# A change to a kernel

A Trainium2 kernel in raw Bass. Each change is traced through the code before it is run; then its result is given, and at the end why.

## The inputs

From the reference program:

~~~python
kernel_name = 'mk_seq_preln_d1_jaxref_r8_18ed53'
~~~

The reference program's inputs, by name, type and shape:

~~~text
L0_attn_x: float32 [4, 512, 128]
L0_attn_W_kqv: float32 [128, 384]
L0_attn_m: float32 [16, 1, 1]
L0_ffn_Wqkv: float32 [6, 128, 3072]
L0_ffn_q_scale: float32 [6, 64]
L0_ffn_k_scale: float32 [6, 64]
L0_ffn_Wo: float32 [6, 1024, 128]
L0_ffn_ln_g: float32 [6, 128]
L0_ffn_ln_b: float32 [6, 128]
L0_ffn_W1: float32 [6, 128, 682]
L0_ffn_b1: float32 [6, 682]
L0_ffn_W2: float32 [6, 341, 128]
L0_ffn_b2: float32 [6, 128]
~~~

## The kernel

This version passes the check below. Parts that the changes do not touch are left out, as marked.

~~~python
from contextlib import ExitStack
import numpy as np
import concourse.bass as bass
from concourse import mybir
F32 = mybir.dt.float32
F32R = mybir.dt.float32r
BF16 = mybir.dt.bfloat16
ALU = mybir.AluOpType
ACT = mybir.ActivationFunctionType
AX_X = mybir.AxisListType.X
P = 128
SEQS, TOK, D = 4, 512, 128
CHUNKS = TOK // P
HEADS = 16
GLOBAL_DIM = D // HEADS
GROUP = 4
SLOT = P // GROUP
MAX_ROW = 3 * GLOBAL_DIM + 4
GROUPS = SEQS * GROUP
# ... lines 20 to 22 left out
DEPTH = 6
DIM_HEAD = 64
INNER = HEADS * DIM_HEAD
PAIRS = INNER // P
WINDOW = 32
BLOCKS = TOK // WINDOW
QK_SCALE = 8.0
FFN = int(D * 4 * 2 / 3)
FFN_TILES = [(j * P, min(P, FFN - j * P)) for j in range(-(-FFN // P))]
NF = len(FFN_TILES)
BODIES = DEPTH * SEQS
HALVES = 2 * BODIES
LN_EPS = 1e-5
MASKED = -1e30
NORM_SHIFT = 20
# ... lines 38 to 43 stand in the diff
    t = np.arange(TOK, dtype=np.float32)
    freqs = t[:, None] * inv_freq[None, :]
    freqs = np.concatenate([freqs, freqs], -1)
    base = ((half + np.float32(0.4 * DIM_HEAD)) / np.float32(1.4 * DIM_HEAD)).astype(np.float32)
    power = ((t - TOK // 2) / np.float32(WINDOW // 2)).astype(np.float32)
    scale = base[None, :] ** power[:, None]
    scale = np.concatenate([scale, scale], -1).astype(np.float32)
    sign = np.where(np.arange(DIM_HEAD) < DIM_HEAD // 2, -1.0, 1.0).astype(np.float32)
# ... lines 52 to 58 stand in the diff
def shape_constants():
    i = np.arange(P)[:, None]
    causal = np.where(np.arange(P)[None, :] <= i, 0.0, MASKED)
    part = np.arange(P)
# ... lines 63 to 85 left out
    mean = np.full((P, P), 1.0 / D, np.float32)
# ... lines 87 to 89 left out
    squares = np.concatenate([eye, mean, in_head, in_pair], 1)
# ... lines 91 to 101 left out
    cols = np.stack([to_q * low_q, low_k, to_q * (real - 2 * low_q), real - 2 * low_k, q_m_hi, q_m_lo,
                     -1.0 * k_m_hi, -1.0 * k_m_lo,
                     np.full(P, LN_EPS), np.full(P, 2.0 ** -64), np.full(P, 0.5 * NORM_SHIFT * np.log(2.0)),
                     np.zeros(P)], 1).astype(np.float32)
# ... lines 106 to 108 left out
def build_program(nc, x, w_kqv, m, w_qkv, q_scale, k_scale, w_o, ln_g, ln_b, w_1, b_1, w_2, b_2,
                  rotary, masks, blocks, wide, out):
    with ExitStack() as ctx:
        def sb(name, shape, dt=F32):
            return ctx.enter_context(nc.sbuf_tensor(name, shape, dt))
        def sem(name):
            return ctx.enter_context(nc.semaphore(name))
        ring = [ctx.enter_context(nc.psum_tensor(f"ring{i}", [P, 2, 512], F32)) for i in range(3)]
# ... lines 117 to 128 left out
        in_head, in_pair = (wide_sb[:, 2 * P + i * SLOT:2 * P + (i + 1) * SLOT] for i in range(2))
        q_pos = wide_sb[:, SQUARES:SQUARES + TOK]
        k_pos = wide_sb[:, SQUARES + TOK:SQUARES + 2 * TOK]
        def const(i, rows=P):
# ... lines 133 to 139 stand in the diff
        x_tok = sb("x_tok", [P, SEQS * CHUNKS, D])
        state = sb("state", [P, SEQS * TOK])
        w_hi = sb("w_hi", [P, 2, PAIRS, P], F32R)
        w_lo = sb("w_lo", [P, 2, PAIRS, P], F32R)
# ... lines 144 to 148 left out
        w2_sb = sb("w2_sb", [P, NF, D])
        xs_parts = sb("xs_parts", [P, 4, TOK], F32R)
        x_flat = x_tok[:].rearrange("p c d -> p (c d)")
# ... lines 152 to 172 stand in the diff
        sq_f = y_f = gates[:, 1, :]
# ... lines 174 to 184 stand in the diff
        m_lo = sq_flat[:, 0:GROUP]
        m_cols = sq_flat[:, 16:16 + 4 * GROUP]
# ... lines 187 to 200 stand in the diff
            "p (i r q) -> p i r q", i=3, r=GROUP)
        ka = [w1_hi[:, 0:TOK], w1_lo[:, 0:TOK], y_hi, y_lo]
        x_rows = nc.dram_tensor("x_rows", (P, SEQS * TOK), F32, kind="Internal").ap()
        r_rows = nc.dram_tensor("r_rows", (2, 8, TOK), F32, kind="Internal").ap()
# ... lines 205 to 211 left out
        s_par = sem("params_loaded")
# ... lines 213 to 215 left out
        s_w = sem("qk_split")
        s_wv = sem("v_weights_loaded")
        s_xst = sem("x_stored")
# ... lines 219 to 221 left out
        v0 = sem("dve_setup")
        s_wo = sem("wo_loaded")
        s_w1 = sem("w1_loaded")
        s_w1s = sem("w1_split")
        s_w2 = sem("w2_loaded")
        s_traw = sem("tables_loaded")
        s_tab = sem("tables_scaled")
# ... lines 229 to 251 left out
        a_inv = sem("g_sums_inverted")
        a_oe = sem("g_heads_normed")
# ... lines 254 to 267 stand in the diff
        s_r = sem("rnorm")
        s_rd = sem("rnorm_stored")
        s_rb = sem("rnorm_spread")
        s_fin = sem("qk_final")
        s_v = sem("v_projected")
        s_ve = sem("v_out")
        s_cp = sem("qk_out")
        s_s = sem("rounded_scores")
        s_mx = sem("max_ready")
        s_tm = sem("max_turned")
        s_nm = sem("max_rows_ready")
        s_st = sem("turned_scores")
# ... lines 280 to 286 left out
        s_oe = sem("attended_out")
        s_nrm = sem("o_feat_ready")
        f_wo = sem("f_wo")
# ... lines 290 to 303 left out
        f_w2 = sem("f_w2")
# ... lines 305 to 318 left out
        PLACE = {step: at for at, step in enumerate(RING)}
# ... lines 320 to 331 left out
        TURNS = turn_order()
# ... lines 333 to 336 left out
        HALF = D // 2
        def some(value):
            return not (isinstance(value, int) and value <= 0)
# ... lines 340 to 343 left out
        def _(sp):
# ... lines 345 to 354 left out
            def load_pair(l, pair):
                sp.dma_start(w_raw[:, pair % 2, :, :],
                             w_qkv[l, :, :].rearrange("d (t n) -> d t n", t=3)[:, 0:2, pair * P:(pair + 1) * P]
                             ).then_inc(s_raw[pair % 2], 16)
            def load_values(l, a):
                at = 2 * INNER + a * INNER // 2
                sp.dma_start(wv_sb[:, 4 * a:4 * a + 4, :],
                             w_qkv[l, :, at:at + INNER // 2].rearrange("d (p n) -> d p n", p=4)).then_inc(s_wv, 16)
            def load_tables(l, par):
                sp.dma_start(tab_sb[:, par * 4 * TOK:(par + 1) * 4 * TOK], rotary.rearrange("p i t -> p (i t)")
                             ).then_inc(s_traw, 16)
            def load_wo(l):
                sp.dma_start(wo_sb[:], w_o[l, :, :].rearrange("(a p) n -> p a n", p=P)).then_inc(s_wo, 16)
            def load_w1(l, par):
                sp.dma_start(tab_sb[:, par * 4 * TOK:par * 4 * TOK + 2 * FFN], w_1[l, :, :]).then_inc(s_w1, 16)
            def load_w2(l):
                sp.dma_start(w2_sb[:, 0:NF - 1, :], w_2[l, 0:(NF - 1) * P, :].rearrange("(a p) n -> p a n", p=P)
                             ).then_inc(s_w2, 16)
                sp.dma_start(w2_sb[0:FFN_TILES[-1][1], NF - 1, :], w_2[l, (NF - 1) * P:FFN, :]).then_inc(s_w2, 16)
            def shifted_input(g, s):
                if some(g - 1):
                    sp.wait_ge(s_v, PAIRS * (g - 1))
# ... lines 377 to 401 stand in the diff
                if some(n - 1):
                    sp.wait_ge(s_ib, 32 * (n - 1))
                sp.dma_start(inv_rows[a, :, :], inv_sums[0:P:8, :]).then_inc(s_id, 16)
            def spread_inverses(n, a):
                if some(n):
                    sp.wait_ge(s_nrm, 2 * n)
                sp.wait_ge(s_id, 16 * (n + 1))
                for h in range(2):
                    sp.dma_start(inv_all[DIM_HEAD * h:DIM_HEAD * (h + 1), :, :, :].rearrange("p a b t -> p (a b) t"),
                                 inv_rows[a, 8 * h:8 * h + 8, :].partition_broadcast(DIM_HEAD)).then_inc(s_ib, 16)
            def body(l, s, par, first, last):
                g = SEQS * l + s
                l_next = l + 1 if s == SEQS - 1 and not last else None
# ... lines 415 to 453 stand in the diff
            load_tables(0, 0)
            load_values(0, 0)
            load_values(0, 1)
            for pair in range(PAIRS):
                if pair >= 2:
                    sp.wait_ge(s_w, pair - 1)
                load_pair(0, pair)
            with nc.allow_non_contiguous_dma("per-feature parameters, once"):
                for i, src in enumerate((q_scale, k_scale)):
                    cols = src.rearrange("l d -> d l")
# ... lines 464 to 471 stand in the diff
                    for j, (at, n) in enumerate(FFN_TILES):
                        sp.dma_start(b1_sb[0:n, k * NF + j, :], b_1[:, off + at:off + at + n].rearrange("l d -> d l")
                                     ).then_inc(s_par, 16)
            load_wo(0)
            load_w2(0)
            load_w1(0, 1)
# ... lines 478 to 496 stand in the diff
                for c in range(CHUNKS):
                    i = s * CHUNKS + c
# ... lines 499 to 505 stand in the diff
            pool.memset(m_col[:], 0.0).then_inc(s_zero, 1)
            def split_pair(l, pair):
                pool.wait_ge(s_raw[pair % 2], 16 * (PAIRS // 2 * l + pair // 2 + 1))
                hi, lo = w_hi[:, :, pair, :], w_lo[:, :, pair, :]
                raw = w_raw[:, pair % 2, :, :].rearrange("p t (h a j) -> p t h a j", h=2, a=2)
                hi, lo = (part.rearrange("p t (h j a) -> p t h a j", h=2, a=2) for part in (hi, lo))
                for a in range(2):
                    one = pool.tensor_tensor(hi[:, :, :, a, :], raw[:, :, :, a, :],
                                             zero.unsqueeze(2).unsqueeze(3).to_broadcast([P, 2, 2, DIM_HEAD // 2]), ALU.add)
                one.then_inc(p_hi, 1)
                pool.wait_ge(p_hi, PAIRS * l + pair + 1)
                for a in range(2):
                    one = pool.tensor_tensor(lo[:, :, :, a, :], raw[:, :, :, a, :], hi[:, :, :, a, :].bitcast(F32),
# ... lines 519 to 528 stand in the diff
                for u in range(2):
                    dst = o_feat[:, 4 * a + 2 * u:4 * a + 2 * u + 2, :].rearrange("p g (q t) -> p g q t", q=2)
                    pool.tensor_tensor(dst, dst, inv_all[:, :, 2 * u:2 * u + 2, :].rearrange("p q g t -> p g q t"),
# ... lines 532 to 538 stand in the diff
                pool.wait_ge(s_xc, g + 1)
                pool.tensor_tensor(lo, raw, hi.bitcast(F32), ALU.subtract).then_inc(s_xs, 1)
            def split_w1(l, par):
                pool.wait_ge(s_w1, 16 * (l + 1))
                if some(l):
                    pool.wait_ge(f_h, 2 * NF * SEQS * l)
                raw = tab_sb[:, par * 4 * TOK:par * 4 * TOK + 2 * FFN]
                pool.tensor_tensor(w1_hi[:], raw, zero.to_broadcast([P, 2 * FFN]), ALU.add).then_inc(p_w1, 1)
                pool.wait_ge(p_w1, l + 1)
                pool.tensor_tensor(w1_lo[:], raw, w1_hi[:].bitcast(F32), ALU.subtract).then_inc(s_w1s, 1)
# ... lines 549 to 574 stand in the diff
                            scale_tables(l + 1, 1 - par)
            pool.wait_ge(s_const, 16 * CONST_LOADS)
            def split_group(g, k):
                j = 2 * g + k
                pool.wait_ge(a_hi, j + 1)
                pool.tensor_tensor(part_hi[:], part_hi[:], (add_q, add_k)[k][:, g % GROUP, :], ALU.add).then_inc(a_mix, 1)
# ... lines 581 to 585 left out
            pool.wait_ge(s_par, 16 * PARAM_LOADS)
# ... lines 587 to 603 left out
        def _(pe):
# ... lines 605 to 753 left out
            def project(g, a, par, i):
                m = 8 * g + 4 * a + i
                pair = 4 * a + i
                pe.wait_ge(s_w, PAIRS * (g // SEQS) + pair + 1)
                if pair == 0:
                    pe.wait_ge(s_xs, g + 1)
                if some(m):
                    pe.wait_ge(s_cos, m)
                xs = (xs_parts[:, 2 * par, :], xs_parts[:, 2 * par + 1, :])
                for k in range(2):
                    mm = three(bank[k][:], (w_hi[:, k, pair, :], w_lo[:, k, pair, :]), xs)
# ... lines 765 to 774 stand in the diff
                mm.then_inc(s_n2, 1)
            def value_tile(g, a, par, t):
                n = 2 * g + a
                if t == 0:
                    pe.wait_ge(s_wv, 16 * (2 * (g // SEQS) + a + 1))
                    if isinstance(n, int) and n == 1:
                        pe.wait_ge(s_ln, 2)
                    elif some(n - 1):
                        pe.wait_ge(s_lns, n - 1)
# ... lines 784 to 795 stand in the diff
                        mm = pe.matmul(N_BANK[SLOT * pair:SLOT * (pair + 1), j * P:(j + 1) * P],
                                       x_shift[:, par, at:at + WINDOW], wv_sb[:, 4 * a + pair, :], start=True, stop=True)
                mm.then_inc(s_v, 1)
            def max_scores(n, a, u):
                if u == 0:
                    pe.wait_ge(s_fin, 2 * n + 2)
                if some(n):
                    pe.wait_ge(s_oe, 2 * n - 1 + u)
                dst = ring[1 + u]
# ... lines 805 to 807 left out
                for pair in range(2):
                    for i in range(CHUNKS):
                        for c in range(4):
                            for h in range(2):
# ... lines 812 to 814 left out
                                at = pair * 2 * P + i * 2 * WINDOW
                                q0, k0 = 2 * WINDOW * w + 1, 2 * WINDOW * (w - 1) + 1 + 2 * skip
                                mm = pe.matmul(dst[SLOT * c:SLOT * (c + 1), h, at + skip:at + 2 * WINDOW],
                                               rot16[rows, a, 2 * u + pair, 0, q0:q0 + 2 * WINDOW - 1:2],
                                               rot16[rows, a, 2 * u + pair, 1, k0:k0 + 2 * (2 * WINDOW - skip) - 1:2],
                                               start=False, stop=(pair == 1 and i == CHUNKS - 1), skip_group_check=True)
                mm.then_inc(s_s, 1)
# ... lines 822 to 828 stand in the diff
                    mm = pe.matmul(N_BANK[MAX_ROWS:MAX_ROWS + 8, i * P:(i + 1) * P],
                                   neg_max[:, i:i + 29:CHUNKS], eye16, start=True, stop=True)
                mm.then_inc(s_tm, 1)
            def turned_scores(n, a, e):
                if e == 0:
                    pe.wait_ge(s_nm, n + 1)
                dst = ring[1 + e]
                for h in range(2):
                    pe.matmul(dst[:, h, :], pick[e][h], key_rows[0:MAX_ROWS + 8, :], start=True, stop=False,
                              skip_group_check=True)
                for j in range(e, BLOCKS, 2):
                    at, wide_ = WINDOW * j, queries(j, e)
                    for pair in range(GROUP):
                        for h in range(2):
                            rows = slice(DIM_HEAD * h, DIM_HEAD * (h + 1))
                            mm = pe.matmul(dst[SLOT * pair:SLOT * (pair + 1), h, at:at + wide_],
                                           rot[rows, a, pair, 1, at:at + WINDOW], rot[rows, a, pair, 0, at:at + wide_],
                                           start=False, stop=(j + 2 >= BLOCKS), skip_group_check=True)
                mm.then_inc(s_st, 1)
# ... lines 848 to 854 stand in the diff
                    for t in range(4):
                        q = (t % 2) * TOK // 2
                        mm = pe.matmul(N_BANK[SLOT * t:SLOT * (t + 1), 0:TOK // 2], in_pair,
                                       probs[:, e, t // 2, q:q + TOK // 2], start=(e == 0), stop=(e == 1))
                mm.then_inc(s_sm, 1)
            def attend_local(n, a, e):
                if e == 0:
                    pe.wait_ge(s_ve, 4 * (n + 1))
                for j in range(e, BLOCKS, 2):
                    at, wide_ = WINDOW * j, queries(j, e)
# ... lines 865 to 874 left out
            def ffn_parts(f):
# ... lines 876 to 906 left out
                def down():
                    pe.wait_ge(f_he, 2 * NF * (f + 1))
# ... lines 909 to 912 left out
                    mm.then_inc(f_w2, 1)
                return {"wo0": out_proj(0), "wo1": out_proj(1), "mean": mean, "var": var, "g0": up(0), "g1": up(1),
                        "g2": up(2), "v0": up(3), "v1": up(4), "v2": up(5), "down": down}
            def nothing():
                pass
            def body(g, par, new=True, old=True, last=False):
                mine = ffn_parts(g - 1) if new else {}
                late = ffn_parts(g - 2) if old else {}
                for a in range(2):
# ... lines 922 to 975 stand in the diff
            project(0, 0, 0, 1)
            value_tile(0, 0, 0, 1)
            norm2(0, 0)
# ... lines 979 to 989 left out
            late, mine = ffn_parts(BODIES - 2), ffn_parts(BODIES - 1)
# ... lines 991 to 1003 left out
        def _(act):
# ... lines 1005 to 1076 left out
                if grp == 1 and s > 0:
                    rstd_of("y", s - 1)
# ... lines 1079 to 1092 stand in the diff
                act.activation(r_norm[:], r_norm[:], ACT.Exp, bias=const(C_SHIFT), scale=-0.5).then_inc(s_r, 1)
            def value_out(n, a, t):
                act.wait_ge(s_v, 4 * n + t + 1)
                if t == 0 and some(n - 1):
                    act.wait_ge(s_o, n - 1)
                act.activation(v_sb[:, a, t * TOK:(t + 1) * TOK], N_BANK[:], ACT.Copy).then_inc(s_ve, 1)
            def max_rows(n):
                act.wait_ge(s_tm, n + 1)
                if some(n):
                    act.wait_ge(s_st, 2 * n)
                act.activation(key_rows[MAX_ROWS:MAX_ROWS + 8, :], N_BANK[MAX_ROWS:MAX_ROWS + 8, :], ACT.Copy
                               ).then_inc(s_nm, 1)
            def exps(n, e):
                act.wait_ge(s_st, 2 * n + e + 1)
                if e == 0 and some(n):
                    act.wait_ge(s_o, n)
                act.activation(probs[:, e, :, :], ring[1 + e][:], ACT.Exp).then_inc(s_e, 1)
# ... lines 1110 to 1139 left out
            def attended_out(n, g, a, u):
                if u == 0:
                    act.wait_ge(s_o, n + 1)
                    if a == 0 and some(g):
                        act.wait_ge(f_wo, g)
                act.activation(o_feat[:, 4 * a + 2 * u:4 * a + 2 * u + 2, :], ring[1 + u][:], ACT.Copy
                               ).then_inc(s_oe, 1)
            def nothing():
                pass
            def body(g, new=True, old=True, first=False, last=False):
                mine = ffn_parts(g - 1) if new else {}
                late = ffn_parts(g - 2) if old else {}
# ... lines 1152 to 1194 stand in the diff
                if i % 2 == 1:
                    rnorm(i // 2)
            body(0, new=False, old=False, first=True)
            body(1, old=False)
            for g in range(2, BODIES - 1):
                body(g)
            body(BODIES - 1, last=True)
# ... lines 1202 to 1208 stand in the diff
        @block.vector
        def _(dve):
            dve.memset(wq_pad[:], 0.0).then_inc(v0, 1)
            dve.memset(wk_pad[:], 0.0).then_inc(v0, 1)
            dve.wait_ge(s_const, 16 * CONST_LOADS)
            dve.wait_ge(v0, 2)
            dve.tensor_copy(blocks_flat, blocks_raw)
            dve.tensor_copy(mask_sb[:], mask_raw).then_inc(v0, 1)
            n = GLOBAL_DIM
            for w, at in ((wq_pad, P), (wk_pad, 0)):
                for k in range(3):
                    dst = w.rearrange("p (h r) -> p h r", r=SLOT)[:, :, k * n:(k + 1) * n]
                    dve.tensor_copy(dst, wkqv_sb[:, at:at + P].rearrange("p (h r) -> p h r", r=n)).then_inc(v0, 1)
# ... lines 1222 to 1322 left out
            def rope(g, a, i):
                n = 2 * g + a
                m = 4 * n + i
# ... lines 1326 to 1338 stand in the diff
                                  tab_sb[:, at:at + 2 * TOK], ALU.mult).then_inc(s_cos, 1)
            def final(n, a, c):
# ... lines 1341 to 1347 stand in the diff
                    dve.wait_ge(s_tm, n)
                dve.wait_ge(s_s, 2 * n + u + 1)
                dve.tensor_reduce(neg_max[:, 16 * u:16 * (u + 1)],
                                  ring[1 + u][:].rearrange("p h (g k) -> p (h g) k", k=2 * WINDOW),
                                  AX_X, ALU.max, negate=True).then_inc(s_mx, 1)
            def ffn_parts(f):
                l = f // SEQS
                at = (f % SEQS) * TOK
                def mid():
                    dve.wait_ge(f_wo, f + 1)
                    dve.tensor_tensor(x_mid[:], F_BANK[:], state[:, bass.ds(at, TOK)], ALU.add).then_inc(f_mid, 1)
# ... lines 1359 to 1362 left out
                def centre():
# ... lines 1364 to 1385 left out
                def residual():
                    dve.wait_ge(f_w2, f + 1)
                    dve.scalar_tensor_tensor(out=state[:, bass.ds(at, TOK)], in0=F_BANK[:],
                                             scalar=vecs[:, 2, bass.ds(l, 1)], in1=x_mid[:],
                                             op0=ALU.add, op1=ALU.add).then_inc(f_x, 1)
                return {"mid": mid, "centre": centre, "norm": norm, "p0": product(0), "p1": product(1),
                        "p2": product(2), "residual": residual}
            def nothing():
                pass
            def body(g, new=True, old=True, last=False):
                mine = ffn_parts(g - 1) if new else {}
                late = ffn_parts(g - 2) if old else {}
                for a in range(2):
# ... lines 1399 to 1427 stand in the diff
            dve.wait_ge(s_par, 16 * PARAM_LOADS)
            dve.wait_ge(a_state, SEQS)
            dve.wait_ge(s_xst, 16)
            dve.memset(x_shift[HALF:P, :, 0:1], 0.0).then_inc(f_x, 1)
# ... lines 1432 to 1439 left out
            late, mine = ffn_parts(BODIES - 2), ffn_parts(BODIES - 1)
# ... lines 1441 to 1467 left out
~~~

## The check

Each version is built for the chip and then run in the instruction-level simulator with its race detector on. The run must end, and the outputs must be finite and agree with the reference within bounds. A version can fail by a data race, a semaphore race, a deadlock, NaN or inf, wrong values, a read of memory that it has not written, or a refusal by the build. The simulator fills memory that was never written with NaN and refuses most reads of bytes that still belong to an earlier tile.

## Change 1, to the kernel above

~~~diff
--- before.py
+++ after.py
@@ -38,6 +38,7 @@
 NORM_CAP = 1e12
 LN_EXP = "natural_log_exp_and_others"
 MAX_ROWS = 64
+SWAP = [i + 1 - 2 * (i % 2) for i in range(SLOT)]
 def rotary_constants():
     half = np.arange(0, DIM_HEAD, 2, dtype=np.float32)
     inv_freq = (1.0 / np.float32(10000.0) ** (half / DIM_HEAD)).astype(np.float32)
@@ -52,7 +53,6 @@
     inv = np.float32(1.0) / scale
     tables = [np.cos(freqs) * scale * np.float32(QK_SCALE), np.sin(freqs) * sign * scale * np.float32(QK_SCALE),
               np.cos(freqs) * inv, np.sin(freqs) * sign * inv]
-    tables[1::2] = [np.roll(x, DIM_HEAD // 2, axis=1) for x in tables[1::2]]
     tables = [x.reshape(TOK, 2, DIM_HEAD // 2).transpose(0, 2, 1).reshape(TOK, DIM_HEAD) for x in tables]
     tables = [tables[i] for i in (0, 2, 1, 3)]
     return np.stack([np.concatenate([x.T, x.T], 0) for x in tables], 1).astype(np.float32)
@@ -133,7 +133,7 @@
             return wide_sb[0:rows, SQUARES + 2 * TOK + i:SQUARES + 2 * TOK + i + 1]
         zero = const(C_ZERO)
         tab_sb = sb("tab_sb", [P, 2 * 4 * TOK])
-        scales = sb("scales", [P, 2, DEPTH])
+        scales = sb("scales", [P, 4, DEPTH])
         vecs = sb("vecs", [P, 3, DEPTH])
         b1_sb = sb("b1_sb", [P, 2 * NF, DEPTH])
         m_col = sb("m_col", [P, GROUP])
@@ -152,21 +152,19 @@
         x_shift = x_flat[:, 0:2 * TOK].rearrange("p (a t) -> p a t", a=2)
         v_sb = sb("v_sb", [P, 2, GROUP * TOK])
         sq = sb("sq", [P, 2, 2, TOK])
-        sin_raw = sb("sin_raw", [P, 2, TOK])
-        raw = [sin_raw[:], x_flat[:, 2 * TOK:4 * TOK].rearrange("p (a t) -> p a t", a=2)]
-        t_sin = sb("t_sin", [P, 2, TOK])
+        swapped = [sb(f"swapped{i}", [P, 2, TOK]) for i in range(2)]
         rot = sb("rot", [P, 2, GROUP, 2, TOK])
         x_out = rot[:].rearrange("p a g i t -> p (a g i t)")[:, 0:SEQS * TOK].rearrange("p (c d) -> p c d", d=D)
         rot16 = rot[:].bitcast(BF16)
         probs = sb("probs", [P, 2, 2, TOK])
-        r_all = sb("r_all", [P, 4, TOK])
-        r_norm = sb("r_norm", [P, TOK])
+        r_all = sb("r_all", [P, 2, 4, TOK])
+        r_norm = x_flat[:, 2 * TOK:3 * TOK]
         neg_max = sb("neg_max", [P, 2 * 4 * CHUNKS], BF16)
         inv_all = sb("inv_all", [P, 2, GROUP, TOK // 2])
         inv_sums = sb("inv_sums", [P, TOK // 2])
         o_feat = sb("o_feat", [P, PAIRS, TOK])
         gates = sb("gates", [P, NF, TOK])
-        x_mid = sb("x_mid", [P, TOK])
+        x_mid = x_flat[:, 3 * TOK:4 * TOK]
         y_parts = sb("y_parts", [P, 2, TOK], F32R)
         y_hi, y_lo = y_parts[:, 0, :], y_parts[:, 1, :]
         x_sh = gates[:, 0, :]
@@ -174,11 +172,11 @@
         rstd_f, x_cen = q_pos, k_pos
         mask_raw = gates[:].rearrange("p a t -> p (a t)")[:, 0:MASKS]
         blocks_raw = state[:, 0:3 * TOK]
-        wkqv_sb = sin_raw[:, 0, 0:3 * P]
+        wkqv_sb = swapped[0][:, 0, 0:3 * P]
         wq_pad = o_feat[:, 0, :]
         wk_pad = o_feat[:, 1, :]
         add_q = o_feat[:, 2:2 + GROUP, :]
-        add_k = r_all
+        add_k = r_all[:, 0, :, :]
         qa = xs_parts
         m_round = sb("m_round", [P, GROUP], F32R)
         sq_flat = sq[:].rearrange("p a b t -> p (a b t)")
@@ -187,14 +185,14 @@
         stats = sq_flat[:, TOK:TOK + CHUNKS * 6].rearrange("p (c k) -> p c k", k=6)
         mean_var = sq_flat[:, 2 * TOK:2 * TOK + CHUNKS * 2].rearrange("p (c k) -> p c k", k=2)
         rstd = sq_flat[:, 3 * TOK:3 * TOK + CHUNKS]
-        x_nrm = x_mid[:, :].rearrange("p (c d) -> p c d", c=CHUNKS)
+        x_nrm = r_all[:, 1, 0, :].rearrange("p (c d) -> p c d", c=CHUNKS)
         probs_flat = probs[:].rearrange("p a b t -> p (a b) t")
         xn_t = [probs_flat[:, 0, :], probs_flat[:, 1, :]]
         part_hi = probs_flat[:, 2, :]
         scaled = probs_flat[:, 3, :]
         inv_flat = inv_all[:].rearrange("p a b t -> p (a b t)")
         v_slots = [[o_feat[:, 6, :], o_feat[:, 7, :], gates[:, 0, :], gates[:, 1, :]],
-                   [t_sin[:, 0, :], t_sin[:, 1, :], gates[:, 2, :], inv_flat[:, 0:TOK]]]
+                   [swapped[1][:, 0, :], swapped[1][:, 1, :], gates[:, 2, :], inv_flat[:, 0:TOK]]]
         row_max = inv_flat[:, TOK:3 * TOK].rearrange("p (b c k) -> p b c k", b=2, c=CHUNKS)
         o_group = inv_flat[:, 3 * TOK:4 * TOK]
         pt_glob = rot[:].rearrange("p a g i t -> p (a g i t)")[:, 0:3 * GROUP * TOK].rearrange(
@@ -254,14 +252,14 @@
         a_x1 = sem("g_x_residual")
         a_yt = sem("g_y_turned")
         a_state = sem("g_state_ready")
-        s_xr = sem("x_shift_loaded")
+        s_xr = [sem(f"x_shift{i}_loaded") for i in range(2)]
         s_xc = sem("x_shift_high")
         s_xs = sem("xs_ready")
         s_p = sem("qk_projected")
         s_sq = sem("qk_squared")
-        s_sin = sem("qk_times_sin")
+        s_sw = sem("halves_swapped")
+        s_sin = sem("swapped_times_sin")
         s_cos = sem("qk_times_cos")
-        s_swap = sem("halves_swapped")
         s_rot = sem("qk_rotated")
         s_n2 = sem("norm2")
         s_ln = sem("norm_ln")
@@ -377,25 +375,19 @@
                     sp.wait_ge(s_xs, g - 1)
                 sp.wait_ge(f_x, 1 if g < SEQS else g - 2)
                 at = s * TOK
-                sp.dma_start(x_shift[0:HALF, s % 2, :], state[0:HALF, at:at + TOK]).then_inc(s_xr, 16)
-                sp.dma_start(x_shift[HALF:P, s % 2, 1:TOK], state[HALF:P, at:at + TOK - 1]).then_inc(s_xr, 16)
-            def swap_halves(m):
-                sp.wait_ge(s_sin, m + 1)
-                if some(m):
-                    sp.wait_ge(s_rot, m)
-                for a in range(2):
-                    sp.dma_start(t_sin[a:P - 1 + a:2, :, :], sin_raw[1 - a:P - a:2, :, :]).then_inc(s_swap, 16)
+                sp.dma_start(x_shift[0:HALF, s % 2, :], state[0:HALF, at:at + TOK]).then_inc(s_xr[g % 2], 16)
+                sp.dma_start(x_shift[HALF:P, s % 2, 1:TOK], state[HALF:P, at:at + TOK - 1]).then_inc(s_xr[g % 2], 16)
             def store_norms(c, k):
                 sp.wait_ge(s_r, c + 1)
                 if some(c - 1):
                     sp.wait_ge(s_rb, 32 * (c - 1))
                 sp.dma_start(r_rows[k, :, :], r_norm[0:P:SLOT // 2, :]).then_inc(s_rd, 16)
             def spread_norms(c, k):
-                if some(c):
-                    sp.wait_ge(s_fin, c)
+                if some(c - 1):
+                    sp.wait_ge(s_fin, c - 1)
                 sp.wait_ge(s_rd, 16 * (c + 1))
                 for h in range(2):
-                    sp.dma_start(r_all[DIM_HEAD * h:DIM_HEAD * (h + 1), :, :],
+                    sp.dma_start(r_all[DIM_HEAD * h:DIM_HEAD * (h + 1), k, :, :],
                                  r_rows[k, h:8:2, :].partition_broadcast(DIM_HEAD)).then_inc(s_rb, 16)
             def store_inverses(n, a):
                 sp.wait_ge(s_inv, n + 1)
@@ -415,39 +407,38 @@
                 for a in range(2):
                     n = 2 * g + a
                     nxt = not (last and s == SEQS - 1 and a == 1)
-                    for i in range(4):
-                        if i == 2 and nxt:
-                            store_norms(2 * n + 2, 0)
-                        if nxt:
-                            swap_halves(4 * n + 4 + i)
-                        if i == 0 and not (first and s == 0 and a == 0):
-                            spread_inverses(n - 1, 1 - a)
-                        if i == 2 and nxt:
-                            spread_norms(2 * n + 2, 0)
-                        if a == 0 and i == 2 and not (last and s == SEQS - 1):
-                            shifted_input(g + 1, (s + 1) % SEQS)
-                        if l_next is not None:
-                            if i == 0:
-                                sp.wait_ge(s_v, 8 * SEQS * l + 28 + 4 * a)
-                                load_values(l_next, a)
+                    if l_next is not None:
+                        sp.wait_ge(s_v, 8 * SEQS * l + 28 + 4 * a)
+                        load_values(l_next, a)
+                        for i in range(2):
                             sp.wait_ge(s_w, PAIRS * l_next + 4 * a + i - 1)
                             load_pair(l_next, 4 * a + i)
-                        if s == 0 and not first and a == 1 and i == 0:
-                            sp.wait_ge(f_wo, SEQS * l)
-                            load_wo(l)
-                        if s == 1 and not first and a == 0 and i == 3:
-                            sp.wait_ge(s_cos, 8 * SEQS * l)
-                            load_w1(l, 1 - par)
-                        if s == 1 and not first and a == 1 and i == 0:
-                            sp.wait_ge(f_w2, SEQS * l)
-                            load_w2(l)
-                        if s == 1 and not last and a == 1 and i == 2:
-                            sp.wait_ge(s_w1s, l + 1)
-                            load_tables(l + 1, 1 - par)
+                    if nxt:
+                        store_norms(2 * n + 2, 0)
+                        spread_norms(2 * n + 2, 0)
+                    if a == 1 and g + 2 < BODIES:
+                        shifted_input(g + 2, (s + 2) % SEQS)
+                    if s == 0 and not first and a == 1:
+                        sp.wait_ge(f_wo, SEQS * l)
+                        load_wo(l)
+                    if s == 1 and not first and a == 0:
+                        sp.wait_ge(s_rot, 8 * SEQS * l)
+                        load_w1(l, 1 - par)
+                    if s == 1 and not first and a == 1:
+                        sp.wait_ge(f_w2, SEQS * l)
+                        load_w2(l)
+                    if s == 1 and not last and a == 1:
+                        sp.wait_ge(s_w1s, l + 1)
+                        load_tables(l + 1, 1 - par)
+                    if l_next is not None:
+                        for i in range(2, 4):
+                            sp.wait_ge(s_w, PAIRS * l_next + 4 * a + i - 1)
+                            load_pair(l_next, 4 * a + i)
                     if nxt:
                         store_norms(2 * n + 3, 1)
                         spread_norms(2 * n + 3, 1)
                     store_inverses(n, a)
+                    spread_inverses(n, a)
             def layer(l, par, first=False, last=False):
                 for s in range(SEQS):
                     body(l, s, par, first, last)
@@ -464,8 +455,10 @@
                     for h in range(2):
                         base = h * DIM_HEAD
                         for a in range(2):
-                            sp.dma_start(scales[base + a:base + DIM_HEAD - 1 + a:2, i, :],
-                                         cols[a * DIM_HEAD // 2:(a + 1) * DIM_HEAD // 2, :]).then_inc(s_par, 16)
+                            for k in range(2):
+                                b = a if k == 0 else 1 - a
+                                sp.dma_start(scales[base + b:base + DIM_HEAD - 1 + b:2, 2 * k + i, :],
+                                             cols[a * DIM_HEAD // 2:(a + 1) * DIM_HEAD // 2, :]).then_inc(s_par, 16)
                 for i, src in enumerate((ln_g, ln_b, b_2)):
                     sp.dma_start(vecs[:, i, :], src.rearrange("l d -> d l")).then_inc(s_par, 16)
                 for k, off in enumerate((FFN, 0)):
@@ -478,19 +471,15 @@
             sp.wait_ge(a_state, SEQS)
             sp.dma_start(x_rows, x_flat).then_inc(s_xst, 16)
             shifted_input(0, 0)
-            swap_halves(0)
-            swap_halves(1)
+            shifted_input(1, 1)
             store_norms(0, 0)
-            swap_halves(2)
             spread_norms(0, 0)
-            swap_halves(3)
             store_norms(1, 1)
             spread_norms(1, 1)
             layer(0, 0, first=True)
             for l in range(1, DEPTH - 1):
                 layer(l, l % 2)
             layer(DEPTH - 1, 1, last=True)
-            spread_inverses(HALVES - 1, 1)
             sp.wait_ge(s_st, 2 * HALVES)
             sp.dma_start(x_out.rearrange("p c d -> p (c d)"), x_rows).then_inc(s_xre, 16)
             for s in range(SEQS):
@@ -499,7 +488,7 @@
                     sp.wait_ge(o_e, i + 1)
                     sp.dma_start(out[s, c * P:(c + 1) * P, :], x_out[:, i, :]).then_inc(s_out, 16)
             sp.wait_ge(s_out, 16 * SEQS * CHUNKS)
-        PARAM_LOADS = 8 + 3 + 2 * NF
+        PARAM_LOADS = 16 + 3 + 2 * NF
         CONST_LOADS = 4 + 4
         @block.gpsimd
         def _(pool):
@@ -519,10 +508,16 @@
                                              ALU.subtract)
                 one.then_inc(s_w, 1)
             def add(m, par, i):
+                l = m // (PAIRS * SEQS)
+                sin = tab_sb[:, (l % 2) * 4 * TOK + 2 * TOK:(l % 2) * 4 * TOK + 4 * TOK].rearrange("p (i t) -> p i t", i=2)
+                part, dst = swapped[m % 2][:], rot[:, par, i, :, :]
+                if m % (PAIRS * SEQS) == 0:
+                    pool.wait_ge(s_tab, l + 1)
+                pool.wait_ge(s_sq, m + 1)
+                pool.tensor_tensor(part, part, sin, ALU.mult).then_inc(s_sin, 1)
+                pool.wait_ge(s_sin, m + 1)
                 pool.wait_ge(s_cos, m + 1)
-                pool.wait_ge(s_swap, 32 * (m + 1))
-                dst = rot[:, par, i, :, :]
-                pool.tensor_tensor(dst, dst, t_sin[:], ALU.add).then_inc(s_rot, 1)
+                pool.tensor_tensor(dst, dst, part, ALU.add).then_inc(s_rot, 1)
             def scale_out(n, g, a):
                 pool.wait_ge(s_ib, 32 * (n + 1))
                 pool.wait_ge(s_oe, 2 * n + 2)
@@ -532,7 +527,7 @@
                                        ALU.mult).then_inc(s_nrm, 1)
             def shifted_parts(g, s):
                 raw, hi, lo = x_shift[:, s % 2, :], xs_parts[:, 2 * (s % 2), :], xs_parts[:, 2 * (s % 2) + 1, :]
-                pool.wait_ge(s_xr, 32 * (g + 1))
+                pool.wait_ge(s_xr[g % 2], 32 * (g // 2 + 1))
                 if some(g - 1):
                     pool.wait_ge(s_p, PAIRS * (g - 1))
                 pool.tensor_tensor(hi, raw, zero.to_broadcast([P, TOK]), ALU.add).then_inc(s_xc, 1)
@@ -549,26 +544,25 @@
             def scale_tables(l, par):
                 pool.wait_ge(s_traw, 16 * (l + 1))
                 tables = tab_sb[:, par * 4 * TOK:(par + 1) * 4 * TOK].rearrange("p (i t) -> p i t", i=4)
-                for k in range(2):
-                    one = pool.tensor_tensor(tables[:, k:4:2, :], tables[:, k:4:2, :],
-                                             scales[:, k, bass.ds(l, 1)].unsqueeze(2).to_broadcast([P, 2, TOK]), ALU.mult)
+                for k in range(4):
+                    one = pool.tensor_tensor(tables[:, k, :], tables[:, k, :],
+                                             scales[:, k, bass.ds(l, 1)].to_broadcast([P, TOK]), ALU.mult)
                 one.then_inc(s_tab, 1)
             def body(l, s, par, first, last):
                 g = SEQS * l + s
                 for a in range(2):
                     n = 2 * g + a
                     nxt = not (last and s == SEQS - 1 and a == 1)
+                    if a == 0 and not (last and s == SEQS - 1):
+                        shifted_parts(g + 1, (s + 1) % SEQS)
                     for i in range(4):
                         if nxt:
                             add(4 * n + 4 + i, 1 - a, i)
                         if s == SEQS - 1 and not last:
                             pool.wait_ge(s_p, PAIRS * g + 4 * a + i + 1)
                             split_pair(l + 1, 4 * a + i)
-                        if i == 1 and not (first and s == 0 and a == 0):
+                        if i == 0 and not (first and s == 0 and a == 0):
                             scale_out(n - 1, g, 1 - a)
-                        if a == 0 and not (last and s == SEQS - 1):
-                            if i == 3:
-                                shifted_parts(g + 1, (s + 1) % SEQS)
                         if s == 1 and a == 1 and i == 0:
                             split_w1(l, 1 - par)
                         if s == 2 and a == 1 and i == 0 and not last:
@@ -765,10 +759,12 @@
                 mm.then_inc(s_p, 1)
             def norm2(n, c):
                 pe.wait_ge(s_sq, 4 * n + 2 * c + 2)
-                if c == 0:
-                    pe.wait_ge(s_ve, 4 * n + 2)
+                if n == 0:
+                    pe.wait_ge(s_ve, 2 * c + 2)
+                elif c == 0:
+                    pe.wait_ge(s_nm, n)
                 else:
-                    pe.wait_ge(s_ve, 4 * n + 4)
+                    pe.wait_ge(s_ve, 4 * n + 3)
                 for t in range(4):
                     mm = pe.matmul(N_BANK[SLOT * t:SLOT * (t + 1), :], in_head, sq[:, t // 2, t % 2, :],
                                    start=True, stop=True)
@@ -784,12 +780,11 @@
                 elif t == 1:
                     pe.wait_ge(s_ve, 4 * n + 1)
                 elif t == 2:
-                    if some(n):
-                        pe.wait_ge(s_nm, n)
-                    else:
-                        pe.wait_ge(s_ln, 1)
+                    pe.wait_ge(s_ln, 2 * n + 1)
+                elif n == 0:
+                    pe.wait_ge(s_ve, 3)
                 else:
-                    pe.wait_ge(s_ve, 4 * n + 3)
+                    pe.wait_ge(s_ln, 2 * n + 2)
                 for j in range(4):
                     for pair in range(GROUP):
                         at = WINDOW * (4 * t + j)
@@ -822,7 +817,7 @@
             def turn_max(n, last):
                 pe.wait_ge(s_mx, 2 * n + 2)
                 if not last:
-                    pe.wait_ge(s_ln, 2 * n + 3)
+                    pe.wait_ge(s_ve, 4 * n + 6)
                 else:
                     pe.wait_ge(s_lns, n)
                 for i in range(CHUNKS):
@@ -848,7 +843,7 @@
             def sum_probs(n, last):
                 pe.wait_ge(s_e, 2 * n + 2)
                 if not last:
-                    pe.wait_ge(s_ln, 2 * n + 4)
+                    pe.wait_ge(s_ve, 4 * n + 8)
                 else:
                     pe.wait_ge(s_nm, n + 1)
                 for e in range(2):
@@ -922,54 +917,46 @@
                     n = 2 * g + a
                     end = last and a == 1
                     gn, an, parn = (g, 1, par) if a == 0 else (g + 1, 0, 1 - par)
+                    def step(first, second):
+                        (late.get(first, nothing) if a == 0 else mine.get(second, nothing))()
                     if not end:
                         project(gn, an, parn, 0)
                         value_tile(gn, an, parn, 0)
-                    if a == 0:
-                        late.get("v0", nothing)()
-                    else:
-                        mine.get("mean", nothing)()
+                    step("v0", "mean")
                     max_scores(n, a, 0)
                     if not end:
                         project(gn, an, parn, 1)
-                    if a == 0:
-                        late.get("v1", nothing)()
                     max_scores(n, a, 1)
                     if not end:
                         value_tile(gn, an, parn, 1)
-                    if a == 0:
-                        late.get("v2", nothing)()
-                    else:
-                        mine.get("var", nothing)()
+                    step("", "var")
+                    if not end:
+                        project(gn, an, parn, 2)
+                    turn_max(n, end)
+                    step("v1", "")
+                    turned_scores(n, a, 0)
+                    step("v2", "")
                     if not end:
                         norm2(n + 1, 0)
-                    turn_max(n, end)
-                    if not end:
-                        project(gn, an, parn, 2)
-                    turned_scores(n, a, 0)
-                    if a == 0:
-                        late.get("down", nothing)()
-                    if not end:
+                        project(gn, an, parn, 3)
                         value_tile(gn, an, parn, 2)
                     turned_scores(n, a, 1)
                     if not end:
-                        project(gn, an, parn, 3)
+                        norm2(n + 1, 1)
+                    step("down", "g0")
+                    if not end:
+                        value_tile(gn, an, parn, 3)
                     if a == 0:
                         mine.get("wo0", nothing)()
                     else:
-                        mine.get("g0", nothing)()
-                    if not end:
-                        value_tile(gn, an, parn, 3)
-                        norm2(n + 1, 1)
+                        mine.get("g1", nothing)()
                     sum_probs(n, end)
                     attend_local(n, a, 0)
                     if a == 0:
                         mine.get("wo1", nothing)()
                     else:
-                        mine.get("g1", nothing)()
+                        mine.get("g2", nothing)()
                     attend_local(n, a, 1)
-                    if a == 1:
-                        mine.get("g2", nothing)()
             pe.wait_ge(a_state, SEQS)
             project(0, 0, 0, 0)
             value_tile(0, 0, 0, 0)
@@ -1079,14 +1066,16 @@
             state_out(SEQS - 1)
             def squares(n, i):
                 m = 4 * n + i
-                act.wait_ge(s_p, m + 1)
+                act.wait_ge(s_sw, m + 1)
                 if some(2 * n + i // 2):
                     act.wait_ge(s_n2, 2 * n + i // 2)
-                act.activation(sq[:, i % 2, :, :], ring[0][:], ACT.Square).then_inc(s_sq, 1)
+                act.activation(sq[:, i % 2, :, :], swapped[m % 2][:], ACT.Square).then_inc(s_sq, 1)
             def rnorm(c):
                 act.wait_ge(s_n2, c + 1)
                 if some(c):
                     act.wait_ge(s_rd, 16 * c)
+                else:
+                    act.wait_ge(s_xst, 16)
                 act.activation(r_norm[:], N_BANK[:], ACT.Ln, bias=const(C_TINY), scale=float(2 ** NORM_SHIFT)
                                ).then_inc(s_ln, 1)
                 act.wait_ge(s_ln, c + 1)
@@ -1152,43 +1141,36 @@
                 for a in range(2):
                     n = 2 * g + a
                     end = last and a == 1
+                    def step(first_, second):
+                        (late.get(first_, nothing) if a == 0 else mine.get(second, nothing))()
                     if not (first and a == 0):
                         attended_out(n - 1, g, 1 - a, 0)
+                        attended_out(n - 1, g, 1 - a, 1)
                     if not end:
                         squares(n + 1, 0)
-                    if not (first and a == 0):
-                        attended_out(n - 1, g, 1 - a, 1)
-                    if a == 0:
-                        late.get("g2", nothing)()
-                    if not end:
                         value_out(n + 1, 1 - a, 0)
-                    if a == 0:
-                        late.get("gelu", nothing)()
+                    step("gelu", "square")
                     if not end:
                         squares(n + 1, 1)
-                    if a == 1:
-                        mine.get("square", nothing)()
-                    if not end:
                         value_out(n + 1, 1 - a, 1)
+                    step("", "rstd")
+                    max_rows(n)
+                    if not end:
+                        squares(n + 1, 2)
+                    exps(n, 0)
+                    if not end:
                         rnorm(2 * n + 2)
-                    max_rows(n)
-                    if not end:
-                        squares(n + 1, 2)
-                    if a == 1:
-                        mine.get("rstd", nothing)()
-                    exps(n, 0)
-                    if not end:
+                        squares(n + 1, 3)
                         value_out(n + 1, 1 - a, 2)
-                        squares(n + 1, 3)
                     exps(n, 1)
-                    if a == 1:
-                        mine.get("g0", nothing)()
+                    if not end:
+                        rnorm(2 * n + 3)
+                    step("", "g0")
                     if not end:
                         value_out(n + 1, 1 - a, 3)
-                        rnorm(2 * n + 3)
+                    step("", "g1")
                     invert_sums(n)
-                    if a == 1:
-                        mine.get("g1", nothing)()
+                    step("", "g2")
             for i in range(4):
                 squares(0, i)
                 value_out(0, 0, i)
@@ -1202,7 +1184,6 @@
             late, mine = ffn_parts(BODIES - 2), ffn_parts(BODIES - 1)
             attended_out(HALVES - 1, BODIES - 1, 1, 0)
             attended_out(HALVES - 1, BODIES - 1, 1, 1)
-            late["g2"]()
             late["gelu"]()
             for key in ("square", "rstd", "g0", "g1", "g2", "gelu"):
                 mine[key]()
@@ -1326,13 +1307,12 @@
                 l = g // SEQS
                 if a == 0 and i == 0:
                     dve.wait_ge(s_tab, l + 1)
-                dve.wait_ge(s_sq, m + 1)
-                if some(m):
-                    dve.wait_ge(s_swap, 32 * m)
+                dve.wait_ge(s_p, m + 1)
+                if some(m - 1):
+                    dve.wait_ge(s_rot, m - 1)
                 at = (l % 2) * 4 * TOK
                 both = ring[0][:].rearrange("p a t -> p (a t)")
-                dve.tensor_tensor(sin_raw[:].rearrange("p a t -> p (a t)"), both,
-                                  tab_sb[:, at + 2 * TOK:at + 4 * TOK], ALU.mult).then_inc(s_sin, 1)
+                dve.stream_shuffle(swapped[m % 2][:].rearrange("p a t -> p (a t)"), both, SWAP).then_inc(s_sw, 1)
                 if i == 0 and some(n - 1):
                     dve.wait_ge(s_st, 2 * n - 2)
                 dve.tensor_tensor(rot[:, a, i, :, :].rearrange("p a t -> p (a t)"), both,
@@ -1341,7 +1321,7 @@
                 dve.wait_ge(s_rb, 32 * (2 * n + c + 1))
                 dve.wait_ge(s_rot, 4 * n + 2 * c + 2)
                 dst = rot[:, a, 2 * c:2 * c + 2, :, :].rearrange("p g i t -> p (g i) t")
-                dve.scalar_tensor_tensor(out=dst, in0=r_all[:], scalar=NORM_CAP, in1=dst, op0=ALU.min, op1=ALU.mult
+                dve.scalar_tensor_tensor(out=dst, in0=r_all[:, c, :, :], scalar=NORM_CAP, in1=dst, op0=ALU.min, op1=ALU.mult
                                          ).then_inc(s_fin, 1)
             def maxima(n, u):
                 if u == 0 and some(n):
@@ -1399,29 +1379,25 @@
                     n = 2 * g + a
                     end = last and a == 1
                     gn, an = (g, 1) if a == 0 else (g + 1, 0)
+                    def step(first, second):
+                        (late.get(first, nothing) if a == 0 else mine.get(second, nothing))()
+                    final(n, a, 1)
                     if not end:
                         rope(gn, an, 0)
-                    final(n, a, 1)
-                    if a == 0:
-                        late.get("p0", nothing)()
-                    else:
-                        mine.get("centre", nothing)()
+                    step("", "centre")
+                    maxima(n, 0)
                     if not end:
                         rope(gn, an, 1)
-                    maxima(n, 0)
-                    if a == 0:
-                        late.get("p1", nothing)()
                     maxima(n, 1)
-                    if a == 0:
-                        late.get("p2", nothing)()
+                    step("p0", "")
                     if not end:
                         rope(gn, an, 2)
-                    if a == 0:
-                        late.get("residual", nothing)()
-                    else:
-                        mine.get("norm", nothing)()
+                    step("p1", "norm")
+                    step("p2", "")
                     if not end:
                         rope(gn, an, 3)
+                    step("residual", "")
+                    if not end:
                         final(n + 1, 1 - a, 0)
                     if a == 0:
                         mine.get("mid", nothing)()
~~~

### Trace

1. The hunks in order.
 - `SWAP`, a 32-entry shuffle mask. The `np.roll` of the sine tables goes.
 - `scales` grows to 4 columns.
 - `sin_raw`/`t_sin` become `swapped[0..1]`. `r_all` gets two halves. `r_norm` and `x_mid` move into `x_flat`.
 - Aliases `wkqv_sb`, `add_k`, `x_nrm`, `v_slots` move.
 - `s_xr` becomes a pair; `s_swap` becomes `s_sw`.
 - SP: `swap_halves` goes, `shifted_input` runs two sequences ahead, `spread_norms` waits one final less, loads are reordered.
 - Scale loads go from 8 to 16.
 - Pool: `add` multiplies by sine in place, `shifted_parts` moves earlier, four table scalings.
 - PE: new N_BANK waits and order.
 - ACT: squares read `swapped`; reordered.
 - DVE: `rope` shuffles PSUM to SBUF; reordered.

2. Values. Formerly sine multiplied the source row and the DMA then exchanged neighbours. Now `stream_shuffle(..., SWAP)` exchanges first: i=0 reads 1, i=1 reads 0, up to 30 and 31. Exchange comes first and stays inside a 32-partition quadrant; because it comes first, sine must be in destination order, and dropping the roll does that. The learned scale belongs to the source, so sine needs the partner's scale. With `b = 1 - a` for k=1, columns 2 and 3 hold partner q and k. Tables are ordered q cos, k cos, q sin, k sin, and `tables[:, k, :]` takes `scales[:, k, ...]`. They match. Load count is 2*2*2*2=16, as `PARAM_LOADS` says. Squares of exchanged rows have the same per-head sum.

3. Shuffle legality: fp32 in from ring[0], fp32 out in SBUF, 1024 elements. VectorE may read PSUM, and one PSUM input is within the Trainium skill's PSUM page. What `project` writes in ring[0] is now read only by DVE; `project` waits `s_cos >= m`, which follows the shuffle on the strict FIFO vector queue.

4. Does `swapped` get overwritten early? For m=2, DVE waits `s_rot >= 1`, so add 0 is done. Add 0 waited `s_sq >= 1`, so ACT had read the buffer, then `s_sin >= 1` before using the product. m=0 and m=1 need no wait inside the loop; their setup users precede `a_state`. For m=191 the wait is 190, add 189. Closed.

5. Sine table lifetime. Pool reads parity l%2 after `s_tab >= l+1`. `load_w1(l, 1 - par)` now waits `s_rot >= 32*l`, which is every add of layer l-1. The old `s_cos` wait would not cover Pool's read; the new one does.

6. Aliases in `x_flat`. It is stored to `x_rows` with `s_xst`. DVE waits `s_xst` before any `mid`; ACT waits it in `rnorm(0)`. `x_nrm` sits in `r_all[:, 1, 0, :]`, first overwritten by spread 1, long after `a_state`. Net growth is about 4 KiB per partition plus small columns; the total cannot be formed from the printed lines.

7. x_shift. `shifted_input(0)` and `(1)` use different semaphores, 32 each. For g=2, SP waits `s_v >= 8` and `s_xs >= 1`, so slot 0 is free and its 32 was consumed; Pool then waits `32*(2//2+1)=64`. For g=23 it waits `s_v >= 176`, `s_xs >= 22`, `f_x >= 21`, and residual 19 gives 1+20=21. It is issued in body 21, a=1, after that residual in a=0. Good.

8. N_BANK for a middle half n, with n'=n+1: V0 waits `s_lns >= n`; V1 `s_ve >= 4n'+1`; turn_max `s_ve >= 4n+6`, which is V1's copy; norm2(0) `s_nm >= n'`; V2 `s_ln >= 2n'+1`; norm2(1) `s_ve >= 4n'+3`; V3 `s_ln >= 2n'+2`; sum_probs `s_ve >= 4n+8`. Each waits for the previous reader. At n=0: norm2(0) waits `s_ve >= 2`, V2 `s_ln >= 1`, V3 `s_ve >= 3`, norm2(1) `s_ve >= 4`. For the final half turn_max waits `s_lns >= n`. Closed.

9. Norm spreads. `spread_norms(c)` waits `s_fin >= c-1`: final c-2 has freed half k. `store_norms(c)` waits `s_rb >= 32*(c-1)`, spreads up to c-2. Can spread c+1 be issued with spread c in flight, so that `s_rb >= 32*(c+1)` is met by a mixture? The waits do not exclude it: `s_r` for 2n+3 comes through rope 3, which precedes `final` on DVE. The Trainium skill's DMA page warns of two DMAs sharing one semaphore. Between the two issues stands a full store of r_norm whose `s_rd` SP waits for, plus two squares and a norm2, each longer than a bare issue. On the run the earlier spread's increments should be in first. `load_values` of both halves on `s_wv` likewise leaves two loads in flight with a wait for 16 in the passing kernel, so a detector that objects to mere possibility would seem to object there too. The suspicion remains a risk, not a certainty.

10. Deadlock, half a=0. PE: P0 V0 v0 S0 P1 S1 V1 P2 turn v1 T0 v2 N0 P3 V2 T1 N1 down V3 wo0 sum. DVE: final, rope0, max0, rope1, max1, p0, rope2, p1, p2, rope3, residual, final, mid. P2 needs rope1, which needs max0, which needs S0: earlier. v1 needs p0, after max1 and S1: earlier. v2 needs p1, after rope2 and P2: earlier. rope2 needs add 0, which needs squares 0. N0 needs squares 1 and max_rows. ACT's squares 2 needs N0, and only then exps 0 for T0, already issued. N1 needs squares 3, rope3, p2, v2: earlier. V3 needs rnorm after exps 1 and T1. No cycle.

11. Half a=1: mean, centre, square, var, rstd follow in that order before max_rows; norm comes after rope2, g0 after N1. ACT g0 stands before V3's copy, g1 before invert_sums, g2 after it; PE issues g0, V3, g1, sum, g2. Consistent. Removing `late["g2"]` from the tail matches g2 now running inside the body.

12. Pool and SP in the last sequence of a layer: pairs 0 and 1 are loaded before the norms, so add 1 is not held; pairs 2 and 3 wait `s_w` 8l'+1 and +2, which Pool supplies. scale_out(n-1) needs spread_inverses(n-1), at the end of SP's previous half, whose `s_nrm >= 2*(n-1)` is already met. No cycle.

13. Weighing: arithmetic, buffers, banks and order close. The riskiest new access is the double-buffered r_all spread, whose buffer is closed by `sp.wait_ge(s_fin, c - 1)`; its shared `s_rb` count is the remaining doubt, a semaphore race if the detector counts it. Space is a lesser one. The forecast is a pass.

Verdict before the run: it passes the check (chance of passing: 66 in 100).

### Result

The version failed with a semaphore race.

~~~text
SemaphoreRace: SP (I-124) increments semaphore 161:rnorm_spread from 32 to 48 and is not ordered after DVE (I-37001)'s wait for it >= 32, which can be met by SP (I-119) (incremented it to 16), SP (I-120) (incremented it to 32) and also by SP (I-120) (incremented it to 32) and this update: on hardware the wait may pass after either.
~~~

## Trying a fix

Step 9 found it: SP I-119 and I-120 are spread 0, I-124 belongs to spread 1, and DVE I-37001 is a wait on `s_rb` for 32. `spread_norms` must wait for the previous spread's full count; `load_values` gets the same guard on `s_wv`.

~~~diff
--- before.py
+++ after.py
@@ -356,4 +356,6 @@
                              ).then_inc(s_raw[pair % 2], 16)
             def load_values(l, a):
+                if some(2 * l + a):
+                    sp.wait_ge(s_wv, 16 * (2 * l + a))
                 at = 2 * INNER + a * INNER // 2
                 sp.dma_start(wv_sb[:, 4 * a:4 * a + 4, :],
@@ -387,4 +389,6 @@
                     sp.wait_ge(s_fin, c - 1)
                 sp.wait_ge(s_rd, 16 * (c + 1))
+                if some(c):
+                    sp.wait_ge(s_rb, 32 * c)
                 for h in range(2):
                     sp.dma_start(r_all[DIM_HEAD * h:DIM_HEAD * (h + 1), k, :, :],
~~~

SP issues spread c only after `s_rb` holds 32*c, so its increments follow every increment that the wait for 32*c counted. The two halves of `r_all` stay, and no final is waited for. Both new waits need only DMAs already issued by SP, so they add no cycle. The risk is a second fault hidden by this early stop, most likely in the reordered banks or an alias whose other users are left out. Chance of passing: 70 in 100.

The patched version passed the check.

The run confirms that the wait in `spread_norms` removes the reported race and that both new waits let the run end; the patched version was not run on a chip. It cures the fault. The words "no final is waited for" hold only of the new wait: `sp.wait_ge(s_fin, c - 1)` still waits for final c-2. The patch gives up having two spreads in flight, and at setup the overlap of the two value loads. The `load_values` hunk was not tested alone, so no run shows that it was needed. The older `s_rb` wait in `store_norms` is now redundant.

## Why change 1 failed

The deciding rule: an increment that a wait did not count is safe when it is ordered after that wait, or after the increments that the wait counted. Before the change, `sp.wait_ge(s_fin, c)` gave the first order; the new `sp.wait_ge(s_rb, 32 * c)` gives the second.

The Trainium skill's DMA page says that with two DMAs in flight on one semaphore a wait can pass early, so `final` could read an unfinished `r_all`.

The trace in hindsight. Step 9 went wrong after finding the exact place. It asked whether `s_rb >= 32*(c+1)` could be met by a mixture, answered that "The waits do not exclude it", and then marked the risk down on duration: "the earlier spread's increments should be in first". A store, squares and a norm2 are elapsed time, not a wait on spread c. Nor do all of them have to stand between the two issues: in the ACT `body`, `squares(n + 1, 2)` comes before `rnorm(2 * n + 2)`, so before spread 2n+2 is issued, and `squares(n + 1, 3)` and the second norm2 do not wait for the store that this spread waits for. Running c=1 through `if some(c - 1)` would have shown no `s_fin` wait at all.

The comparison with `s_wv` was no proof either. Its two loads do look alike in the printed lines, and the message does not explain why the checker accepts them; but the change had removed an ordering from `s_rb` specifically.

The same step's reading of the wait in `store_norms` as "spreads up to c-2" holds, though not by the count alone: on DVE `final(n, a, 1)`, which waits for every spread up to 2n+1, stands ahead of `rope(gn, an, 0)`, and the `s_r` wait for norm 2n+2 comes through that rope. Step 13 then ranked the doubt below a pass.

To carry over. When a buffer is doubled and the wait before its refill is relaxed by one, check whether both in-flight DMAs still count on one semaphore: unless a wait orders the later increments after the consumer's wait, or after the increments which that wait counts, a wait that counts only the first DMA can be a race, however long the work between them.
